# A change to a kernel

A Trainium2 kernel in raw Bass. Each change is traced through the code before it is run; then its result is given, and at the end why.

## The inputs

The reference program's inputs, by name, type and shape:

~~~text
x: float32 [8, 128, 256]
ctx_2048: float32 [8, 128, 256]
mask_BxS2_bk0: bool [8, 128]
mask_BxS2_ik0: int32 [8, 128]
g_xattn: float32 [2]
g_ffn: float32 [2]
L0_ffn_w1: float32 [1024, 256]
L0_ffn_w2: float32 [1024, 256]
L0_ffn_w3: float32 [256, 1024]
L1_xattn_Wq: float32 [256, 256]
L1_xattn_bq: float32 [256]
L1_xattn_Wk: float32 [256, 256]
L1_xattn_bk: float32 [256]
L1_xattn_Wv: float32 [256, 256]
L1_xattn_bv: float32 [256]
L1_xattn_Wo: float32 [256, 256]
L1_xattn_bo: float32 [256]
L1_xattn_ln_gamma: float32 [256]
L1_xattn_ln_beta: float32 [256]
L1_xattn_residual_scale: float32 []
L1_ffn_w_gate: float32 [1024, 256]
L1_ffn_w_up: float32 [1024, 256]
L1_ffn_w_down: float32 [256, 1024]
~~~

## The kernel

This version passes the check below. Parts that the changes do not touch are left out, as marked.

~~~python
import math
from contextlib import ExitStack
import concourse.bass as bass
from concourse import mybir
P = 128
NT = 8
D = 256
DC = D // P
FF = 1024
FC = FF // P
HALF = FF // 2
GS = 64
# ... lines 13 to 23 left out
NEG = 1e30
MAGIC = 1.5 * 2.0 ** 23
CLIP = 50.0
# ... lines 27 to 32 stand in the diff
I32 = mybir.dt.int32
ALU = mybir.AluOpType
ACT = mybir.ActivationFunctionType
AX = mybir.AxisListType
def live(u):
    return 0 <= u < NT
def need(eng, sem, value):
    if value > 0:
        eng.wait_ge(sem, value)
# ... lines 42 to 44 left out
def gated_block(nc, x, ctx, ctx_t, mask_b, mask_i, scalars, w0_in, w3_0, wqkvo, bq, bk, bv, bo,
                gamma, beta, w1_in, wd_1, ident_in, heads_in, out):
    with ExitStack() as stack:
        def sb(name, shape, dt=F32):
            return stack.enter_context(nc.sbuf_tensor(name, shape, dt))
        def sem(name):
            return stack.enter_context(nc.semaphore(name))
        X = sb("X", [P, NT, D])
# ... lines 53 to 61 stand in the diff
        TANHG = sb("TANHG", [P, 4])
        VG = sb("VG", [P, NT])
        ident = sb("ident", [P, P])
        HM = sb("HM", [P, HPC])
        ONES = sb("ONES", [P, P])
        WARM = sb("WARM", [P, 1])
# ... lines 68 to 74 stand in the diff
        WLO = sb("WLO", [P, 3, DC * FF], F32R)
        WQK = sb("WQK", [P, 4, DC, D])
        BQ = sb("BQ", [P, DC])
        BK = sb("BK", [P, DC])
# ... lines 79 to 95 left out
        SM = sb("SM", [P, 2, P])
        NMX = sb("NMX", [P, 2])
        EX = sb("EX", [P, 2, P])
        SUM = sb("SUM", [P, 2])
        RC = sb("RC", [P, 1])
        RR = sb("RR", [P, 1])
        ET = sb("ET", [P, 2, P])
# ... lines 103 to 105 left out
        XQ = sb("XQ", [P, 2, D])
        XQH = sb("XQH", [P, 2, DC, P], F32R)
        XQL = sb("XQL", [P, 2, DC, P], F32R)
# ... lines 109 to 114 stand in the diff
        HQH = sb("HQH", [P, FC, P], F32R)
        HQL = sb("HQL", [P, FC, P], F32R)
# ... lines 117 to 124 stand in the diff
        QM = sb("QM", [P, 2, DC, 2, P])
        PR = HBQ[:].rearrange("p (b a) n -> p b (a n)", b=2)
        RD = sb("RD", [P, P // 2])
        OT = sb("OT", [P, D])
# ... lines 129 to 133 left out
        HTH = SGN[:, 0, :].rearrange("p (c n) -> p c n", c=DC)
# ... lines 135 to 139 left out
        PB = [stack.enter_context(nc.psum_tensor(f"PB{i}", [P, 512], F32)) for i in range(8)]
        def sgn(m, c, a, b):
            return SGN[:, m, c * FF + a:c * FF + b]
        def sgn3(j):
            return SGN[:, 2, j * D:(j + 1) * D]
        def wcol(W, m, c, j):
            return W[:, m, c * FF + j * P:c * FF + (j + 1) * P]
# ... lines 147 to 150 left out
        def flat(W):
            return W[:].rearrange("p m n -> p (m n)")
# ... lines 153 to 160 stand in the diff
        set_c = sem("set_c")
        set_q = sem("set_q")
        st_in, mv_in = sem("st_in"), sem("mv_in")
        st_done, mv_ready = sem("st_done"), sem("mv_ready")
        ve_ready, rstd_ready = sem("ve_ready"), sem("rstd_ready")
# ... lines 166 to 183 stand in the diff
            sem("d_" + n) for n in ("ln", "t", "hh", "hl", "gu", "sil", "g", "gh", "gl", "dn",
                                    "sum"))
        stored = sem("stored")
        block = stack.enter_context(nc.Block())
        @block.sync
        def _(sp):
            for part, ts in (("x", slice(0, NT // 2)), ("x2", slice(NT // 2, NT))):
                sp.dma_start(X[:, ts, :], x.rearrange("t p d -> p t d")[:, ts, :]
# ... lines 192 to 212 stand in the diff
            for i in range(NT // 2):
                sp.wait_ge(x_done, 2 * i + 3 * NT + 2)
                sp.dma_start(o[i], X[:, 2 * i:2 * i + 2, :]).then_inc(stored, 16)
            sp.wait_ge(stored, 16 * NT // 2)
        @block.gpsimd
        def _(pool):
            nc.gpsimd.memset(MHALF[:], -0.5).then_inc(set_pool, 1)
            nc.gpsimd.memset(ONES[:], 1.0).then_inc(set_pool, 1)
            nc.gpsimd.memset(V1[:], 0.0).then_inc(set_pool, 1)
            nc.gpsimd.memset(SEL[:], 0.0).then_inc(set_pool, 1)
            pool.wait_ge(set_pool, 4)
            for r in range(2 * CT4):
                nc.gpsimd.memset(SEL[:, r, r:r + 1], 1.0).then_inc(set_pool, 1)
            nc.gpsimd.memset(SEL[:, 0, 2 * CT4:], 1.0).then_inc(set_pool, 1)
# ... lines 227 to 230 left out
            pool.wait_ge(set_pool, 1)
# ... lines 232 to 237 left out
            pool.wait_ge(ld["ident"], 16)
# ... lines 239 to 281 left out
            def v_tile(t, p):
                for e in range(2):
                    need(pool, c_pv, t - 1)
                    nc.gpsimd.tensor_tensor(
# ... lines 286 to 290 left out
                        ALU.add).then_inc(c_v, 1)
            def step_c(t, p):
# ... lines 293 to 303 left out
                if live(t - 2):
                    pool.wait_ge(c_d1, t - 1)
                    nc.gpsimd.tensor_tensor(D2[:], D1[:], GAM[:], ALU.mult).then_inc(c_d2, 1)
                    pool.wait_ge(c_d2, t - 1)
                    pool.wait_ge(c_xb, t - 1)
                    nc.gpsimd.tensor_tensor(X[:, t - 2, :], X[:, t - 2, :], D2[:], ALU.add
                                            ).then_inc(x_done, 1)
                if live(t):
                    pool.wait_ge(ln_done, t + 1 + 2 * NT)
                    nc.gpsimd.tensor_tensor(X[:, t, :], X[:, t, :], BET[:], ALU.add
                                            ).then_inc(c_xb, 1)
            quantised_h(NT - 1, 1, 1)
# ... lines 316 to 322 stand in the diff
            pipeline(step_c, lag=3)
        @block.vector
        def _(dve):
            def stats_sum(t, p, m):
                dve.wait_ge(x_done, m + 1)
                nc.vector.bn_stats(ST[:, p, :], X[:, t, :]).then_inc(st_done, 1)
# ... lines 329 to 339 left out
            def norm(t, p, stage):
                n = t + stage * NT
                need(dve, xt_done, n - 1)
                if stage == 0:
                    dve.wait_ge(rstd_ready, 1 if t < NT // 2 else 2)
                else:
                    dve.wait_ge(rstd_ready, n - NT + 3)
                nc.vector.tensor_scalar(XH[:, p, :], X[:, t, :], MVS[:, bass.ds(t, 1), 0],
                                        RSTD[:, bass.ds(t, 1)], ALU.subtract, ALU.mult
                                        ).then_inc(ln_done, 1)
            for half in range(2):
                ts = range(half * NT // 2, (half + 1) * NT // 2)
                dve.wait_ge(ld[("x", "x2")[half]], 16)
                for t in ts:
                    nc.vector.bn_stats(STA[:, t, :], X[:, t, :]).then_inc(st_in, 1)
                for t in ts:
                    dve.wait_ge(st_in, t + 1)
                    nc.vector.bn_aggr(MVS[:, t, :], STA[:, t, :]).then_inc(mv_in, 1)
                dve.wait_ge(mv_in, ts[-1] + 1)
# ... lines 359 to 396 stand in the diff
                    norm(t + 2, p, 0)
                if live(t - 1):
                    dve.wait_ge(a_rc, 2 * t)
                    dve.wait_ge(a_ro, t)
                    nc.vector.scalar_tensor_tensor(
                        out=X[:, t - 1, :], in0=PB[7 - p][:, 0:D], scalar=RR[:],
                        in1=X[:, t - 1, :], op0=ALU.mult, op1=ALU.add).then_inc(x_done, 1)
                if live(t - 2):
                    stats_mean(t - 2, p, t - 2)
                if live(t - 1):
# ... lines 407 to 419 stand in the diff
                return buf.rearrange("p (g s) -> p g s", s=GS)
            def x_absmax(t, p):
                dve.wait_ge(ln_done, t + NT + 1)
                nc.vector.tensor_reduce(XSD[:, p, :], x_view(XH[:, p, :]), AX.X, ALU.max,
                                        apply_absolute_value=True).then_inc(b_xd, 1)
            def x_step(t, p):
                dve.wait_ge(b_xd, 5 * t + 1)
                nc.vector.tensor_scalar(XSD[:, p, :], XSD[:, p, :], Q_EPS, 1.0 / QB, ALU.max,
                                        ALU.mult).then_inc(b_xd, 1)
# ... lines 429 to 440 left out
            def x_quantised(t, p):
                dve.wait_ge(b_xd, 5 * t + 5)
                nc.vector.tensor_tensor(x_view(XQ[:, p, :]), x_view(XV[:]),
                                        XSD[:, p, :].unsqueeze(2).broadcast_to(x_groups),
                                        ALU.mult).then_inc(b_xq, 1)
# ... lines 446 to 467 left out
            def h_product(t, p, half):
# ... lines 469 to 471 left out
                nc.vector.scalar_tensor_tensor(
                    out=h_part(p, half), in0=PB[2 * half + 1][:], scalar=WSC[:, 1:2],
                    in1=SIL[:, half, :], op0=ALU.mult, op1=ALU.mult).then_inc(b_h, 1)
# ... lines 475 to 480 left out
            def h_step(t, p, half):
                dve.wait_ge(b_am, 2 * t + half + 1)
                nc.vector.tensor_scalar(HSD[:, p, h_groups(half)], HSD[:, p, h_groups(half)],
                                        Q_EPS, 1.0 / QB, ALU.max, ALU.mult).then_inc(b_sd, 1)
# ... lines 485 to 488 left out
            def update_b(u, p):
                dve.wait_ge(b_y, 2 * u + 2)
                nc.vector.scalar_tensor_tensor(
                    out=X[:, u, :], in0=PB[7][:, 0:D], scalar=WSC[:, 2:3], in1=X[:, u, :],
                    op0=ALU.mult, op1=ALU.add).then_inc(x_done, 1)
            def lo_h(u, k):
                dve.wait_ge(b_hh, 2 * u + k + 1)
                js = slice(4 * k, 4 * k + 4)
# ... lines 497 to 502 stand in the diff
                if quant:
                    norm(u, pu, 1)
# ... lines 505 to 533 left out
                    lo_x(u, pu)
                if live(t - 2):
# ... lines 536 to 547 stand in the diff
            nc.vector.tensor_tensor(BQM[:], BQ[:].unsqueeze(2).broadcast_to([P, DC, 2]),
                                    PAR[:].unsqueeze(1).broadcast_to([P, DC, 2]), ALU.mult
                                    ).then_inc(set_q, 1)
            nc.vector.tensor_scalar(SC_HI[:], MASKI[:], 0.5, None, ALU.is_gt).then_inc(set_dve, 1)
            nc.vector.tensor_scalar(RES[:], GATES[:, 4:5], 0.0, RES_MAX, ALU.max, ALU.min
                                    ).then_inc(set_dve, 1)
            dve.wait_ge(set_dve, n0 + 2)
            nc.vector.tensor_scalar(SC_HI[:], SC_HI[:], EXP_HI, EXP_LO, ALU.mult, ALU.max
                                    ).then_inc(set_dve, 1)
            nc.vector.tensor_scalar(BO[:], BO[:], RES[:], None, ALU.mult).then_inc(set_dve, 1)
            nc.vector.tensor_scalar(GAM[:], GAM[:], TANHG[:, 1:2], None, ALU.mult
                                    ).then_inc(set_dve, 1)
            nc.vector.tensor_scalar(BET[:], BET[:], TANHG[:, 1:2], None, ALU.mult
# ... lines 561 to 573 stand in the diff
            lo_h(NT - 1, 0)
            update_b(NT - 2, 0)
# ... lines 576 to 651 left out
            def update_d(g):
                for k in range(TPG):
# ... lines 654 to 656 left out
                    if k == 2:
                        dve.wait_ge(d_dn, FC * (g + 1))
                    nc.vector.scalar_tensor_tensor(
                        out=X[:, t, :], in0=down_bank(g, k), scalar=TANHG[:, 3:4],
                        in1=X[:, t, :], op0=ALU.mult, op1=ALU.add).then_inc(x_done, 1)
            for n in range(2, NG * FC):
# ... lines 663 to 670 left out
                if n >= FC and n % FC == 1:
                    update_d(n // FC - 1)
# ... lines 673 to 681 stand in the diff
                nc.scalar.activation(WARM[:], TANHG[:, 0:1], func).then_inc(set_act, 1)
                warm.count += 1
                act.wait_ge(set_act, warm.count)
            warm.count = 1
            def copy_ht(t, p, bank, ready, used, done, base=0):
                act.wait_ge(ready, t + base + 1)
# ... lines 688 to 704 stand in the diff
                    need(act, a_te, t - 1)
                    need(act, a_rc, 2 * t - 2)
                    nc.scalar.activation(EX[:, p, :], SM[:, p, :], ACT.Exp,
                                         bias=NMX[:, p:p + 1], accum_out=SUM[:, p:p + 1]
# ... lines 709 to 741 stand in the diff
                    act.wait_ge(ld["wd"], 16)
                s = bass.ds(t * D, D)
                nc.scalar.copy(WHI[:, :, s], WRAW[:, :, s]).then_inc(w_hi, 1)
            def q_out(t):
                act.wait_ge(set_q, 2)
                act.wait_ge(c_q, t + 1)
                need(act, c_s, 4 * (t - 1))
                for c in range(DC):
                    for e in range(2):
                        nc.scalar.activation(QM[:, t % 2, c, e, :],
                                             PB[4][:, D + c * P:D + (c + 1) * P], ACT.Identity,
                                             bias=BQM[:, c, e:e + 1], scale=PAR[:, e:e + 1]
                                             ).then_inc(c_qm, 1)
            def silu(t, half):
                act.wait_ge(b_gu, 2 * t + half + 1)
                need(act, b_h, 2 * t + half - 1)
                nc.scalar.activation(SIL[:, half, :], PB[2 * half][:], ACT.Silu,
                                     scale=WSC[:, 0:1]).then_inc(b_sil, 1)
            def round_h(t, p, half):
                h = HB[:, p, half * HALF:(half + 1) * HALF]
                act.wait_ge(b_v, 2 * t + half + 1)
                nc.scalar.activation(h, h, ACT.Copy, bias=MAGIC).then_inc(b_w, 1)
                act.wait_ge(b_w, 4 * t + 2 * half + 1)
                nc.scalar.activation(h, h, ACT.Copy, bias=-MAGIC).then_inc(b_w, 1)
            def hi_h(u, k):
                act.wait_ge(b_ht, 2 * u + k + 1)
                need(act, b_y, 2 * u + k - 1)
                nc.scalar.copy(HQH[:, 4 * k:4 * k + 4, :].rearrange("p c n -> p (c n)"),
                               PB[5 + k][:]).then_inc(b_hh, 1)
            def step_b(t, p):
                if live(t):
                    silu(t, 0)
                if live(t - 1):
                    round_h(t - 1, 1 - p, 1)
# ... lines 776 to 783 stand in the diff
                    round_h(t, p, 0)
# ... lines 785 to 798 stand in the diff
            hi_h(NT - 1, 0)
            q_out(0)
            hi_h(NT - 1, 1)
            def hi_d(u):
                act.wait_ge(d_t, u + 1)
                nc.scalar.copy(HTH[:, :, bass.ds(u * P, P)],
                               PB[6][:, D:2 * D].rearrange("p (c n) -> p c n", c=DC)
                               ).then_inc(d_hh, 1)
            def exp_c(t, p, b):
                act.wait_ge(c_s, 4 * t + b + 1)
                need(act, c_pv, t - 1)
                nc.scalar.activation(PR[:, p, b * 512:(b + 1) * 512], PB[b][:], ACT.Exp,
                                     scale=1.0 / math.sqrt(HD)).then_inc(c_ex, 1)
            def values_out(u):
                act.wait_ge(c_pv, u + 1)
                need(act, c_o, u)
                nc.scalar.copy(PV[:], PB[6][:, 0:D]).then_inc(c_pc, 1)
# ... lines 816 to 846 left out
            def hi_gu(n):
                act.wait_ge(d_g, n + 1)
                nc.scalar.copy(GUH[:, n % 2, :], GU[:, n % 2, :]).then_inc(d_gh, 1)
            warm(ACT.Silu)
            for n in range(NG * FC):
# ... lines 852 to 859 left out
                    hi_d(NT - 3)
                if n == 1:
# ... lines 862 to 867 stand in the diff
                for c in range(DC):
                    mm = nc.tensor.transpose(PB[bank][:, c * P:(c + 1) * P],
                                             src[:, c * P:(c + 1) * P], ident[:])
                mm.then_inc(done, 1)
            def xt_a(t, p):
                pe.wait_ge(ln_done, t + 1)
                need(pe, a_ht, t - 1)
# ... lines 875 to 881 stand in the diff
                                          start=(c == 0), stop=(c == DC - 1))
                mm.then_inc(a_sc, 1)
            def step_a(t, p):
                if live(t + 1):
# ... lines 886 to 893 stand in the diff
                if live(t):
                    pe.wait_ge(a_et, t + 1)
# ... lines 896 to 901 stand in the diff
            scores_a(0, 0)
            pe.wait_ge(ld["ctx"], 16)
            pipeline(step_a, lag=0)
            def transpose_xq(t, p):
                pe.wait_ge(b_xq, t + 1)
                need(pe, b_xl, t)
                transpose_x(XQ[:, p, :], 4, xt_done)
            def gate_up(t, p, half):
                need(pe, b_h, 2 * t + half - 1)
                a, b = half * HALF, (half + 1) * HALF
                for m in range(2):
                    for c in range(DC):
                        for k, part in enumerate((XQH, XQL)):
                            mm = nc.tensor.matmul(
                                PB[2 * half + m][:], part[:, p, c, :], sgn(m, c, a, b),
# ... lines 917 to 922 stand in the diff
                for j in range(4 * k, 4 * k + 4):
                    for i, part in enumerate((HQH, HQL)):
                        mm = nc.tensor.matmul(PB[7][:, 0:D], part[:, j, :], sgn3(j),
                                              start=(j == 0 and i == 0),
                                              stop=(j == FC - 1 and i == 1))
                mm.then_inc(b_y, 1)
            def transpose_hq(u, p, k):
                if u == 0:
# ... lines 931 to 961 stand in the diff
                    transpose_hq(t - 1, 1 - p, 0)
                if live(t - 2):
# ... lines 964 to 967 left out
                    gate_up(t, p, 1)
                if live(t + 1) and not (t == 0):
# ... lines 970 to 984 stand in the diff
                need(pe, c_qm, 4 * t)
                transpose_x(XH[:, p, :], 4, xt_done)
            def q(t, p):
                pe.wait_ge(c_ht, t + 1)
                for hc in range(DC):
                    for c in range(DC):
                        mm = nc.tensor.matmul(PB[4][:, D + hc * P:D + (hc + 1) * P],
                                              WQK[:, 0, c, hc * P:(hc + 1) * P], HT[:, p, c, :],
                                              start=(c == 0), stop=(c == DC - 1))
                mm.then_inc(c_q, 1)
            def head_sums(u, p):
                pe.wait_ge(c_p, u + 1)
                for c in range(DC):
                    for e in range(2):
                        for half in range(2):
                            r = (2 * c + e) * 2 + half
                            for j in range(CT4):
                                at = head_at(HPC * c + 2 * j + e) + half * (P // 2)
                                mm = nc.tensor.matmul(
# ... lines 1004 to 1006 left out
                mm.then_inc(c_dn, 1)
            def head_values(u, p):
                pe.wait_ge(c_v, 2 * u + 2)
                need(pe, c_pc, u)
                need(pe, d_hl, u - 2)
                for c in range(DC):
                    for e in range(2):
                        for j in range(CT4):
                            h = HPC * c + 2 * j + e
                            mm = nc.tensor.matmul(
# ... lines 1017 to 1019 left out
                mm.then_inc(c_pv, 1)
            def spread_sums(u):
                pe.wait_ge(c_rd, u + 1)
                for k in range(2 * DC):
                    at = D + k * (P // 2)
                    mm = nc.tensor.matmul(PB[7][:, at:at + P // 2], SPREAD[:, k, :], RD[:],
                                          start=True, stop=True)
                mm.then_inc(c_sp, 1)
            def delta(u):
                pe.wait_ge(c_o, u + 1)
                need(pe, c_de, u)
                for c in range(DC):
                    mm = nc.tensor.matmul(PB[5][:, 0:D], OT[:, c * P:(c + 1) * P],
                                          WQK[:, 3, c, :], start=(c == 0), stop=(c == DC - 1))
                mm.then_inc(c_dl, 1)
            def xd_t(u):
                pe.wait_ge(d_ln, u + 1)
                pe.wait_ge(c_pc, min(u + 3, NT))
                need(pe, d_hl, u)
                for c in range(DC):
                    mm = nc.tensor.transpose(PB[6][:, D + c * P:D + (c + 1) * P],
# ... lines 1041 to 1047 stand in the diff
                        rows = slice(HB32 * j, HB32 * (j + 1))
                        if c == 0:
                            need(pe, c_ex, 4 * t - 3 + j)
                        mm = nc.tensor.matmul(PB[j][:, 2 * c * P:2 * (c + 1) * P],
                                              KTA[rows, t, c, :], QM[rows, p, c, :, :],
                                              start=True, stop=True)
                        if c == DC - 1:
                            mm.then_inc(c_s, 1)
            def step_c(t, p):
                if live(t + 1):
                    q(t + 1, 1 - p)
                if t == 1:
                    pe.wait_ge(b_hl, 2 * NT)
                    pe.wait_ge(x_done, 2 * NT)
                    pe.wait_ge(set_spread, 2 * DC)
                if t == NT:
                    pe.wait_ge(c_ex, 4 * NT)
# ... lines 1065 to 1091 left out
            def gate_up_d(n):
# ... lines 1093 to 1098 left out
                for m in range(2):
                    terms = ((HTH, WHI), (HTL, WHI), (HTH, WLO))
                    for c in range(DC):
                        for i, (act_part, w_part) in enumerate(terms):
                            mm = nc.tensor.matmul(
# ... lines 1104 to 1107 left out
            def down_d(n):
# ... lines 1109 to 1113 left out
                for k in range(TPG):
                    ts = slice(k * P, (k + 1) * P)
                    terms = ((GUH, WHI), (GUH, WLO), (GUL, WHI))
                    for i, (act_part, w_part) in enumerate(terms):
                        mm = nc.tensor.matmul(
# ... lines 1119 to 1174 left out
~~~

## The check

Each version is built for the chip and then run in the instruction-level simulator with its race detector on. The run must end, and the outputs must be finite and agree with the reference within bounds. A version can fail by a data race, a semaphore race, a deadlock, NaN or inf, wrong values, a read of memory that it has not written, or a refusal by the build. The simulator fills memory that was never written with NaN and refuses most reads of bytes that still belong to an earlier tile. The race detector takes semaphore waits and drains, with what follows from them, as order. Queue order serves between TensorE's matmuls and transposes, except in the row-tile case below; on another engine it does not order a compute instruction's write after an earlier compute instruction's read, whatever the distance. It also counts as data races, when nothing orders them, two engines on one PSUM bank and 32-partition quadrant, reads included; two matmuls from different row tiles of one tiling mode into one bank and quadrant; and two Pool instructions in which different Q7 cores both read or both write the same 16 partitions, the cores being counted from each operand's start partition. A wait on an engine's compute instruction covers its earlier compute instructions. Most reads of SBUF or PSUM bytes last written under another tensor's name are refused, padding included.

## Change 1, to the kernel above

~~~diff
--- before.py
+++ after.py
@@ -27,6 +27,9 @@
 EXP_HI = math.exp(CLIP)
 EXP_LO = math.exp(-CLIP)
 RES_MAX = 0.3
+WARMUPS = 14
+KV_PARTS = (("k", 0), ("k", 1), ("v", 0), ("k", 2), ("v", 1), ("k", 3), ("v", 2), ("v", 3))
+KV_AT = (1, 2, 3, 4, 5, 6, 7, 8)
 F32 = mybir.dt.float32
 F32R = mybir.dt.float32r
 U8 = mybir.dt.uint8
@@ -53,9 +56,7 @@
         CTX = sb("CTX", [P, NT, D])
         CTXT = sb("CTXT", [P, DC, NT * P])
         MASK8 = sb("MASK8", [P, NT, P], U8)
-        MASKS = sb("MASKS", [P, 2, NT, P])
-        MASKF = MASKS[:, 0, :, :]
-        MASKB = MASKS[:, 1, :, :]
+        KTA = sb("KTA", [P, NT, DC, P])
         MASKI = sb("MASKI", [P, NT], I32)
         SC_HI = sb("SC_HI", [P, NT])
         GATES = sb("GATES", [P, 5])
@@ -68,7 +69,7 @@
         MHALF = sb("MHALF", [P, 1])
         WRAW = sb("WRAW", [P, 3, DC * FF])
         SGN = sb("SGN", [P, 3, DC * FF], F32R)
-        ABSP = sb("ABSP", [P, 3 * NT])
+        ABSP = sb("ABSP", [P, NT + 6])
         ABSS = sb("ABSS", [P, 3])
         WSC = sb("WSC", [P, 3])
         WHI = sb("WHI", [P, 3, DC * FF], F32R)
@@ -109,6 +110,7 @@
         SIL = sb("SIL", [P, 2, HALF])
         HBQ = sb("HBQ", [P, 4, FF])
         HB = HBQ[:, 0:2, :]
+        MASKB = HBQ[:, 3, :].rearrange("p (t n) -> p t n", t=NT)
         HSD = sb("HSD", [P, 2, FF // GS])
         HR = sb("HR", [P, 2, FF // GS])
         HQ = HBQ[:, 2:4, :]
@@ -117,8 +119,6 @@
         V1 = sb("V1", [P, 2, NH, HB32])
         SEL = sb("SEL", [P, 2 * CT4, HB32])
         SPREAD = sb("SPREAD", [P, 2 * DC, P])
-        KTA = MASKS[:].rearrange("p a t n -> p (a t n)").rearrange("p (t c n) -> p t c n", t=NT,
-                                                                    c=DC)
         VA = CTX
         PAR = sb("PAR", [P, 2])
         BQM = sb("BQM", [P, DC, 2])
@@ -153,8 +153,8 @@
         def head_at(h):
             c, j, e = h // HPC, h % HPC // 2, h % 2
             return j * 4 * P + (2 * c + e) * P
-        ld = {n: sem("ld_" + n) for n in ("x", "x2", "ctxt", "ctx", "mask", "small", "ident", "w0",
-                                          "w3", "qk", "bias", "w1", "wd")}
+        ld = {n: sem("ld_" + n) for n in ("x", "x2", "ctxt", "ctx", "mask", "small", "ident", "w0", "w0b",
+                                          "w3", "qk", "kv", "bias", "w1", "wd")}
         set_act, set_dve, set_pool = sem("set_act"), sem("set_dve"), sem("set_pool")
         set_a = sem("set_a")
         set_spread = sem("set_spread")
@@ -166,18 +166,18 @@
         x_done = sem("x_done")
         ln_done = sem("ln_done")
         xt_done = sem("xt_done")
-        a_ht, a_sc, a_mk, a_mb, a_mx = (sem("a_" + n) for n in ("ht", "sc", "mk", "mb", "mx"))
+        a_ht, a_sc, a_mk, a_mx = (sem("a_" + n) for n in ("ht", "sc", "mk", "mx"))
         a_ex, a_te, a_et, a_ro, a_rc = (sem("a_" + n) for n in ("ex", "te", "et", "ro", "rc"))
         w_sgn, w_abs, w_abs1 = sem("w_sgn"), sem("w_abs"), sem("w_abs1")
         w_hi, w_lo = sem("w_hi"), sem("w_lo")
-        wsum, wsc = sem("wsum"), sem("wsc")
+        wsum, wsc, wsum3, wsc3 = sem("wsum"), sem("wsc"), sem("wsum3"), sem("wsc3")
         (b_xd, b_xq, b_xh, b_xl, b_gu, b_sil, b_h, b_am, b_sd, b_r, b_v, b_w, b_hq, b_ht, b_hh,
          b_hl, b_y) = (sem("b_" + n) for n in ("xd", "xq", "xh", "xl", "gu", "sil", "h", "am",
                                                "sd", "r", "v", "w", "hq", "ht", "hh", "hl", "y"))
-        (c_kv, c_kt, c_va, c_v, c_ht, c_q, c_qm, c_s, c_ex, c_p, c_dn,
+        (c_kv, c_kvo, c_v, c_ht, c_q, c_qm, c_s, c_ex, c_p, c_dn,
          c_pv, c_pc, c_rd, c_sp, c_o, c_dl, c_de, c_st, c_mv, c_nm, c_ve, c_r2, c_of, c_d1, c_d2,
          c_xb) = (
-            sem("c_" + n) for n in ("kv", "kt", "va", "v", "ht", "q", "qm",
+            sem("c_" + n) for n in ("kv", "kvo", "v", "ht", "q", "qm",
                                     "s", "ex", "p", "dn", "pv", "pc", "rd", "sp", "o", "dl", "de",
                                     "st", "mv", "nm", "ve", "r2", "of", "d1", "d2", "xb"))
         (d_ln, d_t, d_hh, d_hl, d_gu, d_sil, d_g, d_gh, d_gl, d_dn, d_sum) = (
@@ -192,21 +192,29 @@
                              ).then_inc(ld[part], 16)
             sp.dma_start(CTXT[:], ctx_t.rearrange("c p n -> p c n")).then_inc(ld["ctxt"], 16)
             sp.dma_start(CTX[:], ctx.rearrange("t p d -> p t d")).then_inc(ld["ctx"], 16)
-            sp.dma_start(WRAW[:, 0:2, :].rearrange("p m (c n) -> p m c n", c=DC),
-                         w0_in.rearrange("m c p n -> p m c n")).then_inc(ld["w0"], 16)
-            sp.dma_start(WRAW[:, 2, :].rearrange("p (j n) -> p j n", j=FC),
-                         w3_0.rearrange("j p n -> p j n")).then_inc(ld["w3"], 16)
+            sp.dma_start(WQK[:, 1:3, :, :], wqkvo.rearrange("m c p n -> p m c n")[:, 1:3, :, :]
+                         ).then_inc(ld["kv"], 16)
             sp.dma_start(MASKI[:], mask_i).then_inc(ld["bias"], 16)
             for dst, src in ((BV[:], bv), (BO[:], bo), (GAM[:], gamma), (BET[:], beta)):
                 sp.dma_start(dst, src.partition_broadcast(P)).then_inc(ld["bias"], 16)
             for dst, src in ((BQ[:], bq), (BK[:], bk), (HM[:], heads_in)):
                 sp.dma_start(dst, src).then_inc(ld["bias"], 16)
-            sp.dma_start(WQK[:], wqkvo.rearrange("m c p n -> p m c n")).then_inc(ld["qk"], 16)
+            for m in range(2):
+                sp.dma_start(WRAW[:, m, :].rearrange("p (c n) -> p c n", c=DC),
+                             w0_in.rearrange("m c p n -> p m c n")[:, m, :, :]
+                             ).then_inc(ld[("w0", "w0b")[m]], 16)
+            sp.dma_start(WRAW[:, 2, :].rearrange("p (j n) -> p j n", j=FC),
+                         w3_0.rearrange("j p n -> p j n")).then_inc(ld["w3"], 16)
+            for m in (0, 3):
+                sp.dma_start(WQK[:, m, :, :], wqkvo.rearrange("m c p n -> p m c n")[:, m, :, :]
+                             ).then_inc(ld["qk"], 16)
             sp.wait_ge(w_sgn, NT)
-            sp.wait_ge(w_abs, NT)
+            sp.wait_ge(w_abs, 4)
             sp.wait_ge(w_abs1, NT)
             sp.dma_start(WRAW[:, 0:2, :].rearrange("p m (c n) -> p m c n", c=DC),
                          w1_in.rearrange("m c p n -> p m c n")).then_inc(ld["w1"], 16)
+            sp.wait_ge(w_sgn, NT + 2)
+            sp.wait_ge(w_abs, 6)
             sp.dma_start(WRAW[:, 2, :].rearrange("p (j n) -> p j n", j=FC),
                          wd_1.rearrange("j p n -> p j n")).then_inc(ld["wd"], 16)
             o = out.rearrange("(i b) p d -> i p b d", b=2)
@@ -316,7 +324,7 @@
             w_lo_slice(NT - 1)
             pool.wait_ge(set_c, 1)
             pool.wait_ge(set_pool, 3)
-            pool.wait_ge(c_va, NT)
+            pool.wait_ge(c_kvo, len(KV_PARTS))
             v_tile(0, 0)
             rstd(NT - 2, 2 * NT - 2)
             rstd(NT - 1, 2 * NT - 1)
@@ -359,38 +367,37 @@
                 th = slice(ts[0], ts[-1] + 1)
                 nc.vector.tensor_scalar(MVS[:, th, 1], MVS[:, th, 1], LN_EPS, None, ALU.add
                                         ).then_inc(ve_ready, 1)
-            norm(0, 0, 0)
-            norm(1, 1, 0)
-            dve.wait_ge(ld["mask"], 16)
-            nc.vector.tensor_copy(MASKF, MASK8[:]).then_inc(set_dve, 1)
-            dve.wait_ge(set_dve, 1)
-            nc.vector.tensor_scalar(MASKB, MASKF, -1.0, NEG, ALU.add, ALU.mult
-                                    ).then_inc(set_dve, 1)
-            nc.vector.tensor_reduce(VG[:], MASKF, AX.X, ALU.max).then_inc(set_dve, 1)
-            dve.wait_ge(set_dve, 3)
-            dve.wait_ge(set_act, 1)
-            nc.vector.tensor_scalar(VG[:], VG[:], TANHG[:, 0:1], None, ALU.mult
-                                    ).then_inc(set_a, 1)
+                if half == 0:
+                    norm(0, 0, 0)
+                    norm(1, 1, 0)
+                    dve.wait_ge(ld["mask"], 16)
+                    nc.vector.tensor_scalar(MASKB, MASK8[:], -1.0, NEG, ALU.add, ALU.mult
+                                            ).then_inc(set_dve, 1)
+            def valid_gate():
+                dve.wait_ge(set_dve, 1)
+                nc.vector.tensor_reduce(VG[:], MASKB, AX.X, ALU.max).then_inc(set_dve, 1)
+                dve.wait_ge(set_dve, 2)
+                dve.wait_ge(set_act, 1)
+                nc.vector.tensor_scalar(VG[:], VG[:], -0.5, TANHG[:, 0:1], ALU.is_gt, ALU.mult
+                                        ).then_inc(set_a, 1)
             def step_a(t, p):
                 if live(t):
                     dve.wait_ge(a_sc, t + 1)
                     need(dve, a_ex, t - 1)
                     nc.vector.scalar_tensor_tensor(
                         out=SM[:, p, :], in0=PB[2 + p][:, 0:P], scalar=1.0 / math.sqrt(D),
-                        in1=MASKF[:, t, :], op0=ALU.mult, op1=ALU.mult).then_inc(a_mk, 1)
+                        in1=MASKB[:, t, :], op0=ALU.mult, op1=ALU.add).then_inc(a_mk, 1)
                 if live(t - 1):
                     dve.wait_ge(a_ex, t)
                     nc.vector.reciprocal(RC[:], SUM[:, 1 - p:2 - p]).then_inc(a_rc, 1)
-                if live(t):
-                    dve.wait_ge(a_mk, t + 1)
-                    nc.vector.tensor_tensor(SM[:, p, :], SM[:, p, :], MASKB[:, t, :], ALU.add
-                                            ).then_inc(a_mb, 1)
                 if live(t - 1):
                     dve.wait_ge(a_rc, 2 * t - 1)
+                    if t == 1:
+                        dve.wait_ge(set_a, 1)
                     nc.vector.tensor_tensor(RR[:], RC[:], VG[:, bass.ds(t - 1, 1)], ALU.mult
                                             ).then_inc(a_rc, 1)
                 if live(t):
-                    dve.wait_ge(a_mb, t + 1)
+                    dve.wait_ge(a_mk, t + 1)
                     nc.vector.tensor_reduce(NMX[:, p:p + 1], SM[:, p, :], AX.X, ALU.max,
                                             negate=True).then_inc(a_mx, 1)
                 if live(t + 2):
@@ -407,13 +414,15 @@
                     stats_sum(t - 1, 1 - p, t - 1)
                 if live(t - 2):
                     stats_eps(t - 2, t - 2)
-                if t == 1:
+                if t == 0:
+                    valid_gate()
+                if t == 3:
                     dve.wait_ge(ld["w0"], 16)
-                if live(t - 2):
-                    nc.vector.tensor_reduce(ABSP[:, bass.ds(t - 2, 1)],
-                                            WRAW[:, 0, bass.ds((t - 2) * D, D)], AX.X, ALU.add,
-                                            apply_absolute_value=True).then_inc(w_abs1, 1)
-            dve.wait_ge(set_a, 1)
+                for k in {3: (0, 1), 4: (2, 3), 5: (4, 5), 6: (6,), 7: (7,)}.get(t, ()):
+                    nc.vector.tensor_reduce(ABSP[:, k:k + 1], WRAW[:, 0, k * D:(k + 1) * D],
+                                            AX.X, ALU.add, apply_absolute_value=True
+                                            ).then_inc(w_abs1, 1)
+            dve.wait_ge(set_dve, 1)
             pipeline(step_a, lag=0)
             x_groups = [P, D // GS, GS]
             def x_view(buf):
@@ -497,6 +506,10 @@
                 nc.vector.tensor_tensor(HQL[:, js, :].rearrange("p c n -> p (c n)"), PB[5 + k][:],
                                         HQH[:, js, :].rearrange("p c n -> p (c n)").bitcast(F32),
                                         ALU.subtract).then_inc(b_hl, 1)
+            def down_scale():
+                dve.wait_ge(wsum3, 2)
+                nc.vector.tensor_scalar(WSC[:, 2:3], PB[7][:, D:D + 1], 1.0 / (D * FF),
+                                        TANHG[:, 2:3], ALU.mult, ALU.mult).then_inc(wsc3, 1)
             def step_b(t, p):
                 u, pu = t + 1, 1 - p
                 quant = live(u) and not (t == 0)
@@ -536,12 +549,19 @@
                     stats_eps(t - 2, t - 2 + NT)
                 if live(t - 1):
                     lo_h(t - 1, 1)
+                if t == 0:
+                    dve.wait_ge(w_abs, 6)
+                    nc.vector.tensor_reduce(ABSS[:, 2:3], ABSP[:, NT + 4:NT + 6], AX.X, ALU.add
+                                            ).then_inc(wsum3, 1)
+                if t == 1:
+                    down_scale()
             dve.wait_ge(w_abs1, NT)
-            dve.wait_ge(w_abs, NT)
-            nc.vector.tensor_reduce(ABSS[:], ABSP[:].rearrange("p (m n) -> p m n", m=3), AX.X,
-                                    ALU.add).then_inc(wsum, 1)
+            dve.wait_ge(w_abs, 4)
+            nc.vector.tensor_reduce(ABSS[:, 0:1], ABSP[:, 0:NT], AX.X, ALU.add).then_inc(wsum, 1)
+            nc.vector.tensor_reduce(ABSS[:, 1:2], ABSP[:, NT:NT + 4], AX.X, ALU.add
+                                    ).then_inc(wsum, 1)
             dve.wait_ge(ld["bias"], 16 * 8)
-            n0 = 3
+            n0 = 2
             nc.vector.tensor_reduce(PAR[:], HM[:].rearrange("p (j e) -> p e j", e=2), AX.X,
                                     ALU.add).then_inc(set_q, 1)
             dve.wait_ge(set_q, 1)
@@ -561,13 +581,10 @@
                                     ).then_inc(set_c, 1)
             dve.wait_ge(set_dve, n0 + 5)
             quant_x(1, 1)
-            dve.wait_ge(wsum, 2)
-            nc.vector.tensor_scalar(WSC[:], PB[5][:, 0:3], 1.0 / (D * FF), None, ALU.mult
+            dve.wait_ge(wsum, 3)
+            nc.vector.tensor_scalar(WSC[:, 0:2], PB[5][:, 0:2], 1.0 / (D * FF), None, ALU.mult
                                     ).then_inc(wsc, 1)
             dve.wait_ge(wsc, 1)
-            nc.vector.tensor_scalar(WSC[:, 2:3], WSC[:, 2:3], TANHG[:, 2:3], None, ALU.mult
-                                    ).then_inc(wsc, 1)
-            dve.wait_ge(wsc, 2)
             pipeline(step_b, lag=0)
             norm(0, 0, 2)
             norm(1, 1, 2)
@@ -673,9 +690,9 @@
             update_d(NG - 1)
         @block.scalar
         def _(act):
+            act.dma_start(GATES[:], scalars.partition_broadcast(P)).then_inc(ld["small"], 16)
+            act.dma_start(MASK8[:], mask_b.partition_broadcast(P)).then_inc(ld["mask"], 16)
             act.dma_start(ident[:], ident_in).then_inc(ld["ident"], 16)
-            act.dma_start(MASK8[:], mask_b.partition_broadcast(P)).then_inc(ld["mask"], 16)
-            act.dma_start(GATES[:], scalars.partition_broadcast(P)).then_inc(ld["small"], 16)
             act.wait_ge(ld["small"], 16)
             nc.scalar.activation(TANHG[:], GATES[:, 0:4], ACT.Tanh).then_inc(set_act, 1)
             def warm(func):
@@ -688,17 +705,37 @@
                 need(act, used, t - 1)
                 nc.scalar.copy(HT[:, p, :, :].rearrange("p c n -> p (c n)"), PB[bank][:, 0:D]
                                ).then_inc(done, 1)
-            def sign_slice(t):
-                s = bass.ds(t * 3 * D, 3 * D)
+            def sign_slice(k):
+                s = bass.ds(k * 2 * D, 2 * D)
                 nc.scalar.activation(flat(SGN)[:, s], flat(WRAW)[:, s], ACT.Sign
                                      ).then_inc(w_sgn, 1)
-            def abs_slice(t):
-                for k in range(2):
-                    chunk = 2 * t + k
-                    s = bass.ds((NT + chunk) * D, D)
-                    mm = nc.scalar.activation(flat(WHI)[:, s], flat(WRAW)[:, s], ACT.Abs,
-                                              accum_out=ABSP[:, bass.ds(NT + chunk, 1)])
-                mm.then_inc(w_abs, 1)
+            def abs_slice(k):
+                s = bass.ds(DC * FF + k * 2 * D, 2 * D)
+                nc.scalar.activation(flat(WHI)[:, s], flat(WRAW)[:, s], ACT.Abs,
+                                     accum_out=ABSP[:, NT + k:NT + k + 1]).then_inc(w_abs, 1)
+            def sign_w3(k):
+                if k == 0:
+                    act.wait_ge(ld["w3"], 16)
+                s = slice(k * FF, (k + 1) * FF)
+                nc.scalar.activation(SGN[:, 2, s], WRAW[:, 2, s], ACT.Sign).then_inc(w_sgn, 1)
+            def abs_w3(k):
+                s = slice(k * FF, (k + 1) * FF)
+                nc.scalar.activation(WHI[:, 2, s], WRAW[:, 2, s], ACT.Abs,
+                                     accum_out=ABSP[:, NT + 4 + k:NT + 5 + k]).then_inc(w_abs, 1)
+            def kv_out(n):
+                b, (what, i) = 4 + n % 2, KV_PARTS[n]
+                act.wait_ge(c_kv, n + 1)
+                if n == 0:
+                    act.wait_ge(ld["bias"], 16 * 8)
+                if what == "k":
+                    hc, g = i % DC, i // DC
+                    nc.scalar.activation(KTA[:, 4 * g:4 * g + 4, hc, :],
+                                         PB[b][:].rearrange("p (t n) -> p t n", t=4),
+                                         ACT.Identity, bias=BK[:, hc:hc + 1]).then_inc(c_kvo, 1)
+                else:
+                    nc.scalar.copy(VA[:, 2 * i:2 * i + 2, :],
+                                   PB[b][:].rearrange("p (t n) -> p t n", t=2)
+                                   ).then_inc(c_kvo, 1)
             def step_a(t, p):
                 if live(t):
                     act.wait_ge(a_mx, t + 1)
@@ -709,33 +746,31 @@
                                          ).then_inc(a_ex, 1)
                     act.wait_ge(a_te, t + 1)
                     need(act, a_ro, t - 1)
-                    nc.scalar.copy(ET[:, p, :], PB[4 + p][:, 0:P]).then_inc(a_et, 1)
+                    nc.scalar.copy(ET[:, p, :], PB[2 + p][:, P:2 * P]).then_inc(a_et, 1)
                 if live(t + 2):
                     copy_ht(t + 2, p, p, xt_done, a_sc, a_ht)
-                if t == 1:
+                if t == 3:
                     act.wait_ge(ld["w0"], 16)
-                if t == 2:
-                    act.wait_ge(ld["w3"], 16)
-                if live(t - 1):
+                    for k in range(3):
+                        sign_slice(k)
+                if t == 4:
+                    act.wait_ge(ld["w0b"], 16)
+                if t - 1 in KV_AT:
+                    kv_out(KV_AT.index(t - 1))
+                if t >= 4:
                     sign_slice(t - 1)
-                    abs_slice(t - 1)
+                    abs_slice(t - 4)
             copy_ht(0, 0, 0, xt_done, a_sc, a_ht)
             copy_ht(1, 1, 1, xt_done, a_sc, a_ht)
             pipeline(step_a, lag=0)
+            kv_out(6)
             sign_slice(NT - 1)
+            kv_out(7)
             def hi_x(t, p):
                 act.wait_ge(xt_done, t + NT + 1)
                 need(act, b_gu, 2 * (t - 1))
                 nc.scalar.copy(XQH[:, p, :, :].rearrange("p c n -> p (c n)"), PB[4][:, 0:D]
                                ).then_inc(b_xh, 1)
-            def kv_out(t):
-                act.wait_ge(c_kv, t + 1)
-                for c in range(DC):
-                    nc.scalar.activation(KTA[:, bass.ds(t, 1), c, :],
-                                         PB[5][:, c * P:(c + 1) * P].unsqueeze(1),
-                                         ACT.Identity, bias=BK[:, c:c + 1]).then_inc(c_kt, 1)
-                nc.scalar.copy(VA[:, bass.ds(t, 1), :], PB[5][:, D:2 * D].unsqueeze(1)
-                               ).then_inc(c_va, 1)
             def hi_slice(t):
                 if t == 0:
                     act.wait_ge(ld["w1"], 16)
@@ -776,8 +811,12 @@
                     hi_h(t - 1, 0)
                 if live(t):
                     if t == 0:
+                        sign_w3(1)
                         hi_x(1, 1)
                     silu(t, 1)
+                if t == 0:
+                    abs_w3(0)
+                    abs_w3(1)
                 if live(t + 1) and not (t == 0):
                     hi_x(t + 1, 1 - p)
                 if live(t):
@@ -785,14 +824,13 @@
                 if live(t - 1):
                     hi_h(t - 1, 1)
                 if live(t):
-                    kv_out(t)
                     hi_slice(t)
             hi_x(0, 0)
-            abs_slice(NT - 1)
             warm(ACT.Silu)
+            sign_w3(0)
             act.wait_ge(ld["bias"], 16 * 8)
-            act.wait_ge(a_mb, NT)
-            act.wait_ge(wsc, 2)
+            act.wait_ge(a_mk, NT)
+            act.wait_ge(wsc, 1)
             pipeline(step_b, lag=0)
             copy_ht(0, 0, 4, xt_done, c_q, c_ht, 2 * NT)
             round_h(NT - 1, 1, 1)
@@ -862,6 +900,9 @@
                     centred(NT - 1)
         @block.tensor
         def _(pe):
+            pe.wait_ge(set_pool, 2)
+            for _ in range(WARMUPS):
+                nc.tensor.matmul(PB[7][:, 0:P], ONES[:], ONES[:], start=True, stop=True)
             pe.wait_ge(ld["ident"], 16)
             pe.wait_ge(set_pool, 2 * CT4 + 5)
             def transpose_x(src, bank, done):
@@ -875,7 +916,7 @@
                 transpose_x(XH[:, p, :], p, xt_done)
             def scores_a(t, p):
                 pe.wait_ge(a_ht, t + 1)
-                need(pe, a_mk, t - 1)
+                need(pe, a_et, t - 1)
                 for c in range(DC):
                     mm = nc.tensor.matmul(PB[2 + p][:, 0:P], HT[:, p, c, :],
                                           CTXT[:, c, bass.ds(t * P, P)],
@@ -886,8 +927,7 @@
                     scores_a(t + 1, 1 - p)
                 if live(t):
                     pe.wait_ge(a_ex, t + 1)
-                    need(pe, a_et, t - 1)
-                    nc.tensor.transpose(PB[4 + p][:, 0:P], EX[:, p, :], ident[:]
+                    nc.tensor.transpose(PB[2 + p][:, P:2 * P], EX[:, p, :], ident[:]
                                         ).then_inc(a_te, 1)
                 if live(t + 2):
                     xt_a(t + 2, p)
@@ -896,6 +936,27 @@
                     need(pe, x_done, t - 1)
                     nc.tensor.matmul(PB[6 + p][:, 0:D], ET[:, p, :], CTX[:, t, :],
                                      start=True, stop=True).then_inc(a_ro, 1)
+                if t in KV_AT:
+                    kv(KV_AT.index(t))
+            def kv(n):
+                b, (what, i) = 4 + n % 2, KV_PARTS[n]
+                if n == 0:
+                    pe.wait_ge(ld["kv"], 16)
+                need(pe, c_kvo, n - 1)
+                if what == "k":
+                    hc, g = i % DC, i // DC
+                    for c in range(DC):
+                        mm = nc.tensor.matmul(PB[b][:], WQK[:, 1, c, hc * P:(hc + 1) * P],
+                                              CTXT[:, c, g * 512:(g + 1) * 512],
+                                              start=(c == 0), stop=(c == DC - 1))
+                else:
+                    for k in range(2):
+                        for c in range(DC):
+                            mm = nc.tensor.matmul(
+                                PB[b][:, k * D:(k + 1) * D],
+                                CTXT[:, c, (2 * i + k) * P:(2 * i + k + 1) * P],
+                                WQK[:, 2, c, :], start=(c == 0), stop=(c == DC - 1))
+                mm.then_inc(c_kv, 1)
             xt_a(0, 0)
             xt_a(1, 1)
             pe.wait_ge(ld["ctxt"], 16)
@@ -917,6 +978,9 @@
                                 start=(c == 0 and k == 0), stop=(c == DC - 1 and k == 1))
                 mm.then_inc(b_gu, 1)
             def down_b(u, k):
+                if u == 0 and k == 0:
+                    pe.wait_ge(w_sgn, NT + 2)
+                    pe.wait_ge(wsc3, 1)
                 if k == 0:
                     need(pe, x_done, u + NT)
                 pe.wait_ge(b_hl, 2 * u + k + 1)
@@ -931,31 +995,23 @@
                     pe.wait_ge(x_done, NT)
                 pe.wait_ge(b_hq, 2 * u + k + 1)
                 need(pe, b_hl, 2 * u - 1 + k)
-                if k == 0:
-                    pe.wait_ge(c_va, u + 1)
                 for j in range(4):
                     at = (4 * k + j) * P
                     mm = nc.tensor.transpose(PB[5 + k][:, j * P:(j + 1) * P],
                                              HQ[:, p, at:at + P], ident[:])
                 mm.then_inc(b_ht, 1)
-            def kv(t, p):
-                need(pe, b_hl, 2 * t - 1)
-                for hc in range(DC):
-                    for c in range(DC):
-                        nc.tensor.matmul(PB[5][:, hc * P:(hc + 1) * P],
-                                         WQK[:, 1, c, hc * P:(hc + 1) * P], CTXT[:, c, t * P:(t + 1) * P],
-                                         start=(c == 0), stop=(c == DC - 1))
-                for c in range(DC):
-                    mm = nc.tensor.matmul(PB[5][:, D:2 * D], CTXT[:, c, t * P:(t + 1) * P], WQK[:, 2, c, :],
-                                          start=(c == 0), stop=(c == DC - 1))
-                mm.then_inc(c_kv, 1)
             def step_b(t, p):
                 if live(t):
                     pe.wait_ge(b_xl, t + 1)
                     gate_up(t, p, 0)
+                if t == 1:
+                    pe.wait_ge(wsum3, 1)
+                    nc.tensor.matmul(PB[7][:, D:D + 1], ONES[:], ABSS[:, 2:3], start=True,
+                                     stop=True).then_inc(wsum3, 1)
                 if t == 0:
-                    pe.wait_ge(wsum, 1)
-                    nc.tensor.matmul(PB[5][:, 0:3], ONES[:], ABSS[:], start=True, stop=True
+                    pe.wait_ge(wsum, 2)
+                    pe.wait_ge(c_kvo, 8)
+                    nc.tensor.matmul(PB[5][:, 0:2], ONES[:], ABSS[:, 0:2], start=True, stop=True
                                      ).then_inc(wsum, 1)
                     pe.wait_ge(wsc, 1)
                 if live(t - 1):
@@ -970,15 +1026,15 @@
                     transpose_xq(t + 1, 1 - p)
                 if live(t - 1):
                     transpose_hq(t - 1, 1 - p, 1)
-                if live(t):
-                    kv(t, p)
                 if live(t - 1):
                     down_b(t - 1, 0)
+            kv(7)
             pe.wait_ge(a_et, NT)
+            pe.wait_ge(c_kvo, 7)
             transpose_xq(0, 0)
             pe.wait_ge(w_sgn, NT)
             pe.wait_ge(a_mk, NT)
-            pe.wait_ge(ld["qk"], 16)
+            pe.wait_ge(ld["qk"], 32)
             pipeline(step_b, lag=0)
             def xt_c(t, p):
                 pe.wait_ge(ln_done, t + 1 + 2 * NT)
@@ -1041,7 +1097,6 @@
                                              XD[:, c * P:(c + 1) * P], ident[:])
                 mm.then_inc(d_t, 1)
             def scores(t, p):
-                pe.wait_ge(c_kt, DC * (t + 1))
                 for c in range(DC):
                     pe.wait_ge(c_qm, 4 * t + 2 * (c + 1))
                     for j in range(CT4):
~~~

### Trace

1. Hunks, in the diff's order.
- Constants: `WARMUPS`, `KV_PARTS`, `KV_AT`.
- `MASKS` goes. `KTA` becomes its own tensor, and `MASKB` becomes a view of `HBQ[:, 3, :]`.
- `ABSP` is now [P, NT+6].
- Semaphores added: `w0b`, `kv`, `c_kvo`, `wsum3`, `wsc3`. Removed: `a_mb`, `c_kt`, `c_va`.
- SP: loads reordered and split. `wd` now waits for `w_sgn` 10 and `w_abs` 6.
- Pool: waits `c_kvo` 8.
- DVE: norms and `MASKB` move into half 0; `valid_gate`; fused mask; `ABSP` sums at t=3..7; `down_scale`; `n0 = 2`; `WSC` in two parts.
- ACT: new sign, abs and `kv_out` slices; `ET` comes from `PB[2 + p][:, P:2 * P]`.
- PE: warm-ups in `PB[7]`; E transposes in banks 2/3; K/V in banks 4/5 during step_a; `wsum3` matmul in `PB[7]`.

2. Space. `MASKS` was 2·8·128·4 = 8192 bytes a partition, and `KTA` is 8·2·128·4 = 8192. `ABSP` shrinks. Semaphores grow by two. No growth to worry about.

3. Trip counts. The body of `pipeline` is left out. On ACT, `sign_slice(NT - 1)` follows a pipeline that ran `sign_slice(t - 1)`, and `w_sgn` is awaited at NT, so lag 0 means t = 0..7. New signs: t=3 gives k=0,1,2; t=4..7 give 3..6; the tail gives 7, eight in all. `abs_slice(t - 4)` gives 0..3. PE runs kv(0..6) at t=1..7, then `kv(7)`. ACT runs kv_out(0..5) at t=2..7, then 6 and 7. DVE `w_abs1`: 2+2+2+1+1 = 8. DVE's later calls for tile 7 lie in omitted lines; for t=8 or 9 the new dict gives `()`.

4. `MASKB` in `HBQ`. 8·128 = 1024 columns is exactly FF, and one `tensor_scalar` writes them all under the name `HBQ`. Is it overwritten early? `HB` is planes 0 and 1. Plane 3 is `HQ[:, 1]`, whose writer is in omitted lines, but PE transposes `HQ` after `b_hq`, and quantising follows ACT's `round_h`. ACT enters step_b only after `act.wait_ge(a_mk, NT)`, DVE's last read of `MASKB`. That chain closes it.

5. Mask arithmetic. (1−1)·1e30 = 0 and (0−1)·1e30 = −1e30. Unmasked scores keep their value; masked ones round to −1e30, so exp gives 0, or a uniform row if all are masked. `VG` is (max > −0.5)·tanh, 1 or 0 times the gate. Mixing an immediate with a pointer scalar is legal: the Trainium skill (DVE scalar operands) says an immediate is fp32 whatever the other scalar's dtype. `VG` in place waits `set_dve` 2, and RR waits `set_a` at t=1. The counts from `n0 = 2`: SC_HI 3, RES 4, SC_HI 5, BO 6, GAM 7, which matches `n0 + 5`.

6. Norm in half 0. `norm(0,0,0)` waits `rstd_ready` 1, with `ve_ready` 1 already issued. Pool's rstd setup is left out; the printed `1 if t < NT // 2 else 2` shows one increment per half. `MVS` of tiles 0..3 was awaited through `mv_in` 4. No printed cycle.

7. E transpose beside scores. Could `scores_a(t+2)` clobber tile t's transpose before ACT copies it? `need(pe, a_et, t - 1)` taken at t+2 demands `a_et` t+1, so the copy is done, and through a_te, a_ex, a_mx, a_mk so is DVE's score read. The transpose itself waits `a_ex`, after DVE left the bank. At step t PE wants `a_et` t, whose transpose was issued in step t−1: no cycle. The score group is complete before the transpose touches the bank, so cleared bits cost nothing.

8. K/V banks. kv(n) uses bank 4+n%2 and needs `c_kvo` n−1, so kv_out(n−2) is done. At PE step 7, kv(6) needs 5, i.e. kv_out(4), in ACT step 6, reachable from PE step 6's transpose. kv(7) needs 6, kv_out(5) in ACT step 7. Contents: k parts 0..3 cover hc 0,1 × g 0,1, 512 columns each; v parts cover tiles 2i and 2i+1. In a v part the second group's start clears bits of a finished group, data kept. `WQK[:, 1:3]` is awaited by `ld["kv"]`, and `BK` by `bias`.

9. `VA = CTX`: does kv_out overwrite context still to be read? v0 (n=2) is PE step 3 and writes tiles 0,1, read in steps 0,1. v1 at step 5 writes 2,3; v2 at step 7, after that step's readout, writes 4,5; v3 after the loop writes 6,7. `act.wait_ge(c_kv, n + 1)` covers PE's earlier matmuls, which complete in program order by the Trainium skill (TensorE). Closed.

10. Removed waits `c_kt`, `c_va`. PE waits `c_kvo` 8 in step_b t=0 before anything reads `KTA`; Pool waits 8 before `v_tile`. `PB[4]` for `transpose_xq(0, 0)` waits `c_kvo` 7, kv_out(6). `PB[5]` for the two sums waits 8, and PE waits `wsc` 1 before `transpose_hq` reuses it. Banks 2/3 for gate_up half 1 follow `a_et` NT.

11. Weights. 8 sign slices of 512 cover planes 0 and 1. Slice 3 ends at 2048, so only k≥4 needs `w0b`, awaited at t=4. abs_slice covers plane 1 into `ABSP` 8..11, DVE plane 0 into 0..7, abs_w3 into 12,13. SP's `w1` waits 8, 4 and 8: all readers of planes 0 and 1. `wd` waits for both plane-2 readers. Does hi_slice(0), which waits `wd`, close a loop? Its plane-2 needs, sign_w3(0), sign_w3(1) and abs_w3(0..1), are all earlier on ACT. The same wait orders the scratch writes to `WHI` before hi_slice rewrites them.

12. `WSC[:, 2:3]`. DVE step 0 ends on `w_abs` 6; ACT reaches abs_w3 after silu(0,1), which needs PE's gate_up(0,·,1), not DVE's step end. PE step 1 waits `wsum3` 1, writes `PB[7][:, D:D + 1]`, making 2. DVE's `down_scale` comes after lo_h(0,1), whose transpose PE issues before `down_b(0, 0)`. down_b then waits `wsc3`, keeping PE out of bank 7 while DVE reads. Is DVE's step_a read of bank 7 over? `wsum3` 1 covers DVE's earlier instructions. update_b(0) waits `b_y`, which follows `wsc3`, so the scalar is written and visible. gate_up(1,·,0) needs lo_x inside DVE step 0, before its last wait: no cycle.

13. Totals. `wsum`: two DVE increments, PE waits 2, makes 3, DVE waits 3. ACT's `wsc` 1 covers columns 0 and 1. `ld["qk"]` 32 counts both DMAs.

14. Warm-ups. `set_pool` 2 covers the `ONES` memset, since the wait covers Pool's earlier ones. `PB[7]` is next written by PE itself at t=1, with start=True.

15. Forecast: no fault found. The riskiest access is `MASKB` inside `HBQ`, closed by `act.wait_ge(a_mk, NT)`; next is the late `WSC[:, 2:3]`, closed by `pe.wait_ge(wsc3, 1)`. The remaining risk is an omitted line with a stale count; none is indicated. The version should pass.

Verdict before the run: it passes the check (chance of passing: 84 in 100).

### Result

The version passed the check. It also gave the right result on a Trainium2 chip.

## Why change 1 passed

A near version failed with a semaphore race:

~~~text
SemaphoreRace: DVE (I-482) waits for semaphore $107 ld_w0 >= 16, which can be met by SP (I-65) (incremented it to 16) and also by SP (I-66) (incremented it to 32): on hardware the wait may pass after either.
~~~

From that version to this one:

~~~diff
--- before.py
+++ after.py
@@ -154,5 +154,5 @@
             c, j, e = h // HPC, h % HPC // 2, h % 2
             return j * 4 * P + (2 * c + e) * P
-        ld = {n: sem("ld_" + n) for n in ("x", "x2", "ctxt", "ctx", "mask", "small", "ident", "w0",
+        ld = {n: sem("ld_" + n) for n in ("x", "x2", "ctxt", "ctx", "mask", "small", "ident", "w0", "w0b",
                                           "w3", "qk", "kv", "bias", "w1", "wd")}
         set_act, set_dve, set_pool = sem("set_act"), sem("set_dve"), sem("set_pool")
@@ -203,5 +203,5 @@
                 sp.dma_start(WRAW[:, m, :].rearrange("p (c n) -> p c n", c=DC),
                              w0_in.rearrange("m c p n -> p m c n")[:, m, :, :]
-                             ).then_inc(ld["w0"], 16)
+                             ).then_inc(ld[("w0", "w0b")[m]], 16)
             sp.dma_start(WRAW[:, 2, :].rearrange("p (j n) -> p j n", j=FC),
                          w3_0.rearrange("j p n -> p j n")).then_inc(ld["w3"], 16)
@@ -755,5 +755,5 @@
                         sign_slice(k)
                 if t == 4:
-                    act.wait_ge(ld["w0"], 32)
+                    act.wait_ge(ld["w0b"], 16)
                 if t - 1 in KV_AT:
                     kv_out(KV_AT.index(t - 1))
~~~

The place most easily broken is the split load of `WRAW[:, 0:2, :]`. DVE and ACT want plane 0 at t = 3, before plane 1 is needed, so each waits `ld["w0"]` for 16. That is sound only if every increment of this semaphore that the wait does not count is ordered after the wait or after the increment it counts. The line `).then_inc(ld[("w0", "w0b")[m]], 16)` gives each plane its own, and ACT awaits plane 1 with `act.wait_ge(ld["w0b"], 16)` at t = 4, before `abs_slice(0)`.

In the near version both DMAs incremented `ld["w0"]`. The message says that DVE's wait for 16 can be met by SP (I-65) and also by SP (I-66), likely the m = 0 and m = 1 loads. ACT's wait for 16 at t = 3 stood in the same position. Its later wait for 32 asked for the full total of both and needed no choice between them.

The rule comes from the message, and the Trainium skill (DMA: Bandwidth & Descriptors) agrees: completions of two DMAs in flight on one semaphore mix, so 16 does not show that the first has landed. What the near version would read on the chip is not run. `ld["qk"]` and `ld["bias"]` are shared safely because their waits ask for 32 and 128, the totals.

The trace in hindsight. The forecast was right. Step 11 came nearest to the deciding place: it recounts eight sign slices of 512 and finds that only slices from k = 4 need `w0b`. It never asks whether the wait of 16 on `ld["w0"]` can be met by another DMA, which is the risk the near version shows; of the load semaphores, step 13 counts the total for `qk` only. Steps 3, 4 and 6 rested in part on left-out lines (the body of `pipeline`, the writer of `HQ`, Pool's rstd setup), and the passing result settles those doubts for the check.

To carry over. When one load is split into several DMAs so that a consumer can start on the first part, check that, for a wait for less than the total, every increment it does not count is ordered after the wait or after the increments it counts, or give that part's DMA its own semaphore; a semaphore shared by DMAs with neither order serves only a wait for the full sum.
